# A change to a kernel

A Trainium2 kernel in Tile for eight cores. Each change is traced through the code before it is run; then its result is given, and at the end why.

## The inputs

From the reference program:

~~~python
kernel_name = 'mk_macaron_d1_jaxref_r8_5de910'
_drawn_inputs = setup_float32
def setup_float32(seed: int=0):
    np.random.seed(seed)
    _w = jnp.asarray
    def _L0_attn_setup():
        import jax, jax.numpy as jnp
        import numpy as np
        BATCH, SEQ, D_MODEL, STATE_DIM = (8, 256, 128, 128)
        def _cayley_circulant_eigenvalues(a_params, n):
            half_n = n // 2
            a_full = jnp.zeros((n,), dtype=a_params.dtype)
            a_full = a_full.at[1:half_n].set(a_params[:half_n - 1])
            a_full = a_full.at[half_n + 1:].set(-a_params[:half_n - 1][::-1])
            omega = jnp.fft.fft(a_full).imag
            w2 = omega * omega
            denom = 1.0 + w2
            return ((1.0 - w2) / denom + 1j * (-2.0 * omega / denom)).astype(jnp.complex64)
        key = jax.random.key(0)
        k1, k2, k3, k4 = jax.random.split(key, 4)
        u = jax.random.normal(k1, (BATCH, SEQ, D_MODEL), dtype=jnp.float32)
        a_params = jax.random.normal(k2, (STATE_DIM // 2,), dtype=jnp.float32) * 0.1
        B_w = jax.random.normal(k3, (STATE_DIM, D_MODEL), dtype=jnp.float32) / np.sqrt(D_MODEL).astype(np.float32)
        C_w = jax.random.normal(k4, (D_MODEL, STATE_DIM), dtype=jnp.float32) / np.sqrt(STATE_DIM).astype(np.float32)
        D = jnp.zeros((D_MODEL,), dtype=jnp.float32)
        return {'u': u, 'a_params': a_params, 'B_w': B_w, 'C_w': C_w, 'D': D}
    _L0_attn_in = _L0_attn_setup()
    def _L0_ffn_setup():
        import jax, jax.numpy as jnp
        import numpy as np
        B, S, D = (4, 256, 128)
        E = 8
        F = 512
        T = B * S
        CAP = 160
        key = jax.random.key(0)
        k1, k2, k3, k4 = jax.random.split(key, 4)
        inputs = jax.random.normal(k1, (B, S, D), dtype=jnp.float32)
        gate_w = jax.random.normal(k2, (D, E), dtype=jnp.float32) / np.sqrt(D)
        w1 = jax.random.normal(k3, (E, D, F), dtype=jnp.float32) / np.sqrt(D)
        w2 = jax.random.normal(k4, (E, F, D), dtype=jnp.float32) / np.sqrt(F)
        return {'inputs': inputs, 'gate_w': gate_w, 'w1': w1, 'w2': w2}
    _L0_ffn_in = _L0_ffn_setup()
    _d = {'L0_attn_u': _L0_attn_in['u'], 'L0_attn_a_params': _L0_attn_in['a_params'], 'L0_attn_B_w': _L0_attn_in['B_w'], 'L0_attn_C_w': _L0_attn_in['C_w'], 'L0_attn_D': _L0_attn_in['D'], 'L0_ffn_gate_w': _L0_ffn_in['gate_w'], 'L0_ffn_w1': _L0_ffn_in['w1'], 'L0_ffn_w2': _L0_ffn_in['w2']}
    _x0 = _d['L0_attn_u']
    _d['L0_attn_u'] = jax.random.normal(jax.random.fold_in(jax.random.key(0), 1), (8, 512, 128), dtype=_x0.dtype)
    del _x0
    return _d
def setup_float32(seed=0):
    import zlib
    import numpy as np
    out = dict(_drawn_inputs(seed))
    spreads = {'L0_attn_D': (0.0, 0.8)}
    factors = {}
    for name, (base, spread) in spreads.items():
        noise = np.random.default_rng([zlib.crc32(name.encode()), seed]).standard_normal(out[name].shape)
        drawn = base * np.exp(spread * noise) if base else spread * noise
        out[name] = jnp.asarray(drawn.astype(out[name].dtype))
    for name, factor in factors.items():
        out[name] = (out[name] * factor).astype(out[name].dtype)
    return out
def setup_inputs():
    return {k: jnp.asarray(v).astype(jnp.bfloat16) for k, v in setup_float32(0).items()}
~~~

## The kernel

This version passes the check below. Parts that the changes do not touch are left out, as marked.

~~~python
from contextlib import ExitStack
import ml_dtypes
# ... lines 3 to 8 stand in the diff
ALU = mybir.AluOpType
AF = mybir.ActivationFunctionType
AX = mybir.AxisListType
CAP = 160
NE = 8
STEP = CAP + 1
def input_shard_spec():
    m = ("core_a", "core_b", "hbm")
# ... lines 17 to 21 left out
def _consts():
    i = np.arange(128)
    ident = np.eye(128)
    tri = (i[:, None] <= i[None, :]).astype(np.float64)
# ... lines 26 to 39 left out
    q2 = np.concatenate([qim, -qre], 1)
# ... lines 41 to 61 left out
    fa = np.concatenate([ssin, gs, w8, pt], 1).astype(np.float32).view(ml_dtypes.bfloat16)
    b16 = lambda *x: np.concatenate(x, 1).astype(ml_dtypes.bfloat16)
    bf = np.ascontiguousarray(np.concatenate([b16(a2m, slot), fa, b16(a2, tri, swap)], 1)).view(np.float32)
# ... lines 65 to 68 left out
class Bank:
    def __init__(self):
        self.tile = None
        self.left = 0
        self.use = {}
    def f32(self):
        return self.tile[:]
    def bf(self):
        return self.tile[:].bitcast(BF)
class Plan:
# ... lines 79 to 86 left out
    def op(self, eng, dur, fn, r=(), w=(), acc=(), lat=0.0, boost=0.0, own=0.0, also=(), after=()):
        o = K()
        o.also, o.own = dict(also), own
        o.eng, o.fn, o.lat, o.boost = eng, fn, lat, boost
        o.dur = dur if isinstance(dur, dict) else {e: dur for e in eng}
        o.i = len(self.ops)
        o.deps, o.at = set(), 0.0
        for t in tuple(r):
            assert t in self.writers or t in self.avail, t
            o.deps |= set(self.writers.get(t, ()))
            o.at = max(o.at, self.avail.get(t, 0.0))
        for t in w:
            o.deps |= set(self.writers.get(t, ())) | set(self.readers.get(t, ()))
        for t in r:
            self.readers.setdefault(t, []).append(o.i)
        for t in w:
            self.writers.setdefault(t, []).append(o.i)
        for t in acc:
            self.writers.setdefault(t, []).append(o.i)
        o.after = set()
        for t in after:
            o.after |= set(self.writers[t])
        o.after -= o.deps
        o.banks = [t for t in {*r, *w, *acc} if isinstance(t, Bank)]
        for b in o.banks:
            b.left += 1
        self.ops.append(o)
    def run(self, t0, tiles, filler):
# ... lines 115 to 120 left out
        rank = [0.0] * n
# ... lines 122 to 124 left out
        free = {e: t0 for e in "VAGPS"}
# ... lines 126 to 129 left out
        waiting = {o.i: len(o.deps | o.after) for o in ops}
        ready = {i for i in todo if not waiting[i]}
        last_pe = t0
        while todo:
            cand = []
            for i in ready:
                o = ops[i]
                fresh = [b for b in o.banks if b.tile is None]
# ... lines 138 to 150 left out
                _, t, e = min(opts)
                cand.append((t, -rank[i] - o.own, i, e))
            assert cand, "out of banks"
            t, _, i, e = min(cand)
            here = sorted((r_, t_, i_) for t_, r_, i_, e_ in cand if e_ == e and t_ < t + self.WAIT)
            _, tj, j = here[0]
            if tj <= t + self.LOOK:
                t, i = tj, j
            else:
                fit = [(r_, t_, i_) for r_, t_, i_ in here if t_ + ops[i_].dur[e] <= tj + 0.08]
                if fit:
                    _, t, i = fit[0]
# ... lines 163 to 189 left out
def kernel(tc, ins, outs):
    nc = tc.nc
    V, A, G, PE = nc.vector, nc.scalar, nc.gpsimd, nc.tensor
# ... lines 193 to 196 left out
    with ExitStack() as es:
        pool = es.enter_context(tc.sbuf_pool(name="sb", bufs=1))
        pp = es.enter_context(tc.psum_pool(name="ps", bufs=1))
        def T(shape, dt, name):
            return pool.tile(shape, dt, name=name)
        bank_tiles = [pp.tile([128, 512], F32, name=f"bank{k}") for k in range(8)]
        pfill = bank_tiles.pop()
        B = {}
        for s in (0, 1):
            B["m", s] = T([128, 8, 4], BF, f"mall{s}")
            B["c", s] = T([128, 8, 8], BF, f"call{s}")
            B["ya", s] = T([128, 8, 128], BF, f"ya{s}")
            B["yb", s] = T([128, 2, 128], BF, f"yb{s}")
        for h in range(2):
# ... lines 211 to 222 stand in the diff
        ms.enter_context(tc.manual_schedule())
        x0 = T([128, 4, 128], BF, "x0")
        cb32 = T([128, bfc.shape[1]], F32, "cb")
        cb = cb32[:].bitcast(BF)
        gate = T([128, 8], BF, "gate")
        ap_ = T([64, 1], BF, "ap_")
        ptt = T([128, 16], F32, "ptt")
        NA = 128 + 2 * CAP
        NB = NA + 2 * 298
        dum = T([128, 512], BF, "dum")
        V.memset(dum[:], 0.0)
        ident_ = T([128, 128], BF, "ident")
        cen_ = T([128, 128], BF, "cen")
        ident, cen = ident_[:], cen_[:]
        G.memset(ident, 0.0)
        G.affine_select(out=ident, in_=ident, compare_op=ALU.not_equal, fill=1.0, base=0, pattern=[[-1, 128]],
                        channel_multiplier=1)
        pid = V.partition_id()
        nc.sync.dma_start(out=x0[:], in_=ins["L0_attn_u"][0, :, :].rearrange("(c p) f -> p c f", c=4))
        nc.sync.dma_start(out=cb32[:, 0:NB // 2], in_=d_bf[:, 0:NB // 2])
        nc.sync.dma_start(out=ap_[:], in_=ins["L0_attn_a_params"][:].rearrange("(p a) -> p a", a=1))
        nc.scalar.dma_start(out=gate[:], in_=ins["L0_ffn_gate_w"][:, :])
        A.preload_act_table_set("natural_log_exp_and_others")
        w1r = T([128, 512], BF, "w1r")
        nc.sync.dma_start(out=w1r[:], in_=ins["L0_ffn_w1"][0, :, :])
        nc.sync.dma_start(out=cb32[:, NB // 2:], in_=d_bf[:, NB // 2:])
        w2 = T([128, 4, 128], BF, "w2")
        bw = T([128, 128], BF, "bw")
# ... lines 251 to 256 left out
        a2, tri, swap = (cb[:, NB + 128 * q:NB + 128 * q + 128] for q in range(3))
        fa = cb[:, NA:NB].bitcast(F32)
# ... lines 259 to 263 left out
        ones = T([128, 128], BF, "ones")
        V.memset(ones[:], 1.0)
        eps = T([128, 1], F32, "eps")
        V.memset(eps[:], 1e-5)
        one = T([128, 1], F32, "one")
# ... lines 269 to 271 left out
        E = T([128, 2, 130], F32, "E")
        V.memset(E[:, 0, 0:1], 1.0)
        V.memset(E[:, 1, 0:1], 0.0)
        prefb = T([128, 8], BF, "prefb")
        car = T([128, 4], F32, "car")
        V.memset(car[:, 0:1], 0.0)
        V.tensor_scalar(cen, ident, -1.0 / 128, None, op0=ALU.add)
        def fill(n, w=256):
            for _ in range(n):
                PE.matmul(pfill[:, 0:w], lhsT=dum[:, 0:128], rhs=dum[:, 0:w], start=True, stop=True)
        R = Plan({"x0": 2.62, "cb1": 2.0, "gate": 2.7, "fa": 3.5, "ap": 3.5, "cb2": 3.5, "w1r": 4.0, "cb3": 4.4, "const": 0.5})
        E_ = {"V": V, "A": A, "G": G, "P": PE}
        def v(dur, fn, r=(), w=(), boost=0.0):
            R.op("V", dur, lambda e: fn(), r, w, boost=boost)
        def a(dur, fn, r=(), w=(), boost=0.0):
            R.op("A", dur, lambda e: fn(), r, w, boost=boost)
        def g(dur, fn, r=(), w=(), lat=0.0):
            R.op("G", dur, lambda e: fn(), r, w, lat=lat)
        def p(dur, fn, r=(), w=(), acc=(), boost=0.0):
            R.op("P", dur, lambda e: fn(), r, w, acc, boost=boost)
# ... lines 292 to 297 stand in the diff
            def fn():
                inc = cc.remote_dma_broadcast_einops(dst, src, remote_sem=cc.sems[sem], repeat=pat, **kw)
                cc.wait_inc(cc.sems[sem], inc, acquire=[dst])
            R.op("G", 0.12, lambda e: fn(), r, w, lat=dur_lat, own=30.0)
        ident16_ = T([128, 128], F16, "ident16")
        ident16 = ident16_[:]
        a(0.16, lambda: A.copy(ident16, ident), ["cb1"], ["id16"])
        ghi = T([128, 8], BF, "ghi")
        glo = T([128, 8], BF, "glo")
        pg = Bank()
        p(0.02, lambda: mm(pg.f32()[:, 0:8], cen, gate[:]), ["cb1", "gate"], [pg])
        v(0.07, lambda: V.tensor_copy(ghi[:], pg.f32()[:, 0:8]), [pg], ["ghi"])
        v(0.08, lambda: V.tensor_tensor(glo[:], pg.f32()[:, 0:8], ghi[:], op=ALU.subtract), [pg, "ghi"], ["glo"])
        v(0.07, lambda: V.tensor_copy(ptt[:], fa[:, bass.ds(pid * 16 + 170, 16)]), ["fa"], ["ptt"])
        v(0.07, lambda: V.tensor_copy(prefb[:], ptt[:, 8:16]), ["ptt"], ["prefb"])
        def late(name, key, dst, src, lat=2.3, own=1.0):
            R.op("G", 0.05, lambda e: G.memset(key, 0.0), ["me0"], ["g" + name], own=own)
            R.op("S", 0.42, lambda e: nc.sync.dma_start(out=dst, in_=src), ["g" + name], [name], lat=lat, own=own)
# ... lines 316 to 328 left out
        def table_level(k):
            w = 1 << k
            cm, sm = E[:, 0, w:w + 1], E[:, 1, w:w + 1]
            t1 = T([128, 2, w], F32, f"et{k}")
            prev = [f"Ec{k}", f"Es{k}"]
            if k < 3:
                d = 0.13 + 0.001 * w
                v(d, lambda: V.tensor_scalar(t1[:], E[:, :, 1:1 + w], cm, None, op0=ALU.mult), prev, [f"et{k}"])
                v(d, lambda: V.scalar_tensor_tensor(E[:, 0, w + 1:w + 1 + w], E[:, 1, 1:1 + w], sm, t1[:, 0, :],
                                                    op0=ALU.mult, op1=ALU.subtract, reverse1=True),
                  prev + [f"et{k}"], [f"Ec{k + 1}"], boost=1.6)
                v(d, lambda: V.scalar_tensor_tensor(E[:, 1, w + 1:w + 1 + w], E[:, 0, 1:1 + w], sm, t1[:, 1, :],
                                                    op0=ALU.mult, op1=ALU.add), prev + [f"et{k}"], [f"Es{k + 1}"])
# ... lines 342 to 348 stand in the diff
                  [f"et{k}", f"eu{k}"], [f"Ec{k + 1}"])
                g(d, lambda: G.tensor_tensor(E[:, 1, w + 1:w + 1 + w], t1[:, 1, :], t2[:, 0, :], op=ALU.add),
                  [f"et{k}", f"eu{k}"], [f"Es{k + 1}"])
        for k in range(7):
            table_level(k)
        tabT = T([128, 2, 128], BF, "tabT")
        tab = T([128, 256], BF, "tab")
        rot = T([128, 128], F32, "rot")
        r1 = T([128, 128], F32, "r1")
        bc8 = lambda x: x.unsqueeze(2).to_broadcast([128, 4, 8])
        b4 = lambda x: x.unsqueeze(1).to_broadcast([128, 4, 8])
        def route(M):
# ... lines 361 to 368 left out
            mx = T([128, 4], F32, f"mx{s}")
# ... lines 370 to 375 left out
            v(0.1, lambda: V.tensor_tensor(eq[:], l(), bc8(mx[:]), op=ALU.is_equal), [M.pl, f"mx{s}"], [f"eq{s}"])
            v(0.1, lambda: V.tensor_tensor(eqw[:], eq[:], w8, op=ALU.mult), [f"eq{s}", "fa"], [f"eqw{s}"])
            v(0.1, lambda: V.tensor_reduce(me[:], eqw[:], axis=AX.X, op=ALU.max), [f"eqw{s}"], [f"me{s}"], boost=6)
            send(0.33, 4 * s + 1, B["m", s][:], me[:], [f"me{s}"], [f"mall{s}", f"sent{s}"])
            v(0.1, lambda: V.tensor_tensor(mask[:], w8, bc8(me[:]), op=ALU.is_equal), [f"me{s}"], [f"mask{s}"])
            def count():
                with nc.allow_low_precision("small exact counts"):
                    V.tensor_reduce(cnt[:], mask[:].rearrange("p c e -> p e c"), axis=AX.X, op=ALU.add)
            v(0.1, count, [f"mask{s}"], [f"cnt{s}"])
            send(0.33, 4 * s + 2, B["c", s][:], cnt[:], [f"cnt{s}"], [f"call{s}"])
            pv = Bank()
            toks = [M.fin_tokk(c) for c in range(4)]
            def pvf():
                for c in range(4):
                    mm(pv.f32()[:, 128 * c:128 * c + 128], M.fin_tok(c), cen)
            p(0.28, pvf, toks, [pv])
            pw = M.pl
            if M.fresh:
                pw = Bank()
                def pwf():
                    for c in range(4):
                        o = pw.f32()[:, 8 * c:8 * c + 8]
                        mm(o, M.fin_tok(c), ghi[:], True, False)
                        mm(o, M.fin_tok(c), glo[:], False, True)
                p(0.45, pwf, toks, [pw])
            var = T([128, 4], F32, f"var{s}")
            sq = T([128, 128], F32, f"sq{s}")
            rs = T([128, 4], F32, f"rs{s}")
            for c in range(4):
                a(0.28, lambda c=c: A.activation(sq[:], pv.f32()[:, 128 * c:128 * c + 128], AF.Square,
                                                 accum_out=var[:, c:c + 1]), [pv], [f"var{s}{c}"])
            a(0.19, lambda: A.activation(rs[:], var[:], AF.Ln, scale=1.0 / 128, bias=eps[:]),
              [f"var{s}{c}" for c in range(4)], [f"lnv{s}"])
            a(0.1, lambda: A.activation(rs[:], rs[:], AF.Exp, scale=-0.5), [f"lnv{s}"], [f"rs{s}"])
            lw = lambda: pw.f32()[:, 0:32].rearrange("p (c e) -> p c e", c=4)
            mxw, mk = mx, f"mx{s}"
            if M.fresh:
                mxw, mk = T([128, 4], F32, f"mxw{s}"), f"mxw{s}"
                v(0.1, lambda: V.tensor_reduce(mxw[:], lw(), axis=AX.X, op=ALU.max), [pw], [mk])
            dl = T([128, 4, 8], F32, f"dl{s}")
            w = M.w = T([128, 4], F32, f"w{s}")
            v(0.1, lambda: V.tensor_tensor(dl[:], lw(), bc8(mxw[:]), op=ALU.subtract), [pw, mk], [f"dl{s}"])
            v(0.1, lambda: V.tensor_tensor(dl[:], dl[:], bc8(rs[:]), op=ALU.mult), [f"dl{s}", f"rs{s}"], [f"dm{s}"])
            a(0.12, lambda: A.activation(dl[:], dl[:], AF.Exp), [f"dm{s}"], [f"de{s}"])
            v(0.1, lambda: V.tensor_reduce(w[:], dl[:], axis=AX.X, op=ALU.add), [f"de{s}"], [f"w1{s}"])
            v(0.08, lambda: V.reciprocal(w[:], w[:]), [f"w1{s}"], [f"w2{s}"])
            v(0.08, lambda: V.scalar_tensor_tensor(w[:], w[:], 0.5, rs[:], op0=ALU.mult, op1=ALU.mult),
              [f"w2{s}", f"rs{s}"], [f"w{s}"])
        def expert(M, sizes, na, ng):
            s = M.s
            m = T([128, 32], BF, f"mem{s}")
            cs = T([128, 32], BF, f"cs{s}")
            sl = T([128, 16, 2], BF, f"sl{s}")
            pz = Bank()
            v(0.14, lambda: V.tensor_scalar(m[:], B["m", s][:].rearrange("p r c -> p (r c)"), eid8, None,
                                            op0=ALU.is_equal), [f"mall{s}", "ptt"], [f"m{s}"])
            p(0.03, lambda: mm(pz.f32()[:, 0:32], a2m, m[:], True, False), [f"m{s}", "cb2"], [pz])
            v(0.12, lambda: V.tensor_tensor_scan(cs[:], m[:], zero32[:], 0.0, op0=ALU.add, op1=ALU.add),
              [f"m{s}"], [f"cs{s}"])
            p(0.03, lambda: mm(pz.f32()[:, 0:32], ones[:], cs[:], False, True), [f"cs{s}"], [pz])
            v(0.1, lambda: V.tensor_scalar(sl[:].rearrange("p a b -> p (a b)"), pz.f32()[:, 0:32], -8192.0, None,
# ... lines 437 to 446 stand in the diff
                a = order[g0]
                assert order[g0:g0 + n] == tuple(range(a, a + 2 * n, 2))
                return sl[:, a:a + 2 * n - 1:2, :]
            def gather(t, g0, key, span):
                def fn():
                    for jj in span:
                        j = 2 * order[g0 + jj // 2] + jj % 2
                        mm(px.f32()[:, 0:CAP], M.chunk(j // 4, j % 4), t[:, jj // 2, :, jj % 2], False, q[0] == 15)
# ... lines 455 to 458 left out
            g0 = 0
            for i, n in enumerate(sizes):
                t = T([128, n, CAP, 2], BF, f"oh{s}_{i}")
                v(0.065 + 0.168 * n, lambda t=t, g0=g0, n=n: V.tensor_tensor(
                    t[:], slot.unsqueeze(1).to_broadcast([128, n, CAP, 2]),
                    pairs(g0, n).unsqueeze(2).to_broadcast([128, n, CAP, 2]), op=ALU.is_equal),
                  [f"sl{s}", "cb2"], [f"oh{s}{i}"], boost=0.6 * (len(sizes) - i))
# ... lines 466 to 471 stand in the diff
                    for i in range(4):
                        t = T([128, 2, CAP, 2], BF, f"ohr{s}_{i}")
                        V.tensor_tensor(t[:], slot.unsqueeze(1).to_broadcast([128, 2, CAP, 2]),
                                        sl[:, 8 + 2 * i:10 + 2 * i, :].unsqueeze(2).to_broadcast([128, 2, CAP, 2]),
                                        op=ALU.is_equal)
# ... lines 477 to 483 stand in the diff
            for i in range(na):
                t = T([128, 1, CAP, 2], BF, f"oha{s}_{i}")
                d2 = T([128, 1, CAP, 2], BF, f"d2{s}_{i}")
                for j in range(2):
                    a(0.32, lambda j=j, d2=d2, g0=g0: A.activation(d2[:, 0, :, j], slot1, AF.Square, scale=-1.0,
                                                                  bias=pairs(g0, 1)[:, 0, j:j + 1]),
                      [f"sl{s}", "cb2"], [f"d2{s}{i}{j}"])
                for j in range(2):
                    a(0.32, lambda j=j, d2=d2, t=t: A.activation(t[:, 0, :, j], d2[:, 0, :, j], AF.Relu, scale=-1.0,
                                                                 bias=one[:]), [f"d2{s}{i}{j}"], [f"oha{s}{i}{j}"])
# ... lines 494 to 516 left out
            gr = T([128, 4], F16, f"gr{s}")
            v(0.07, lambda: V.tensor_scalar(t8[:, :, 8], M.me[:], -float(STEP), None, op0=ALU.mult), [f"me{s}"], [f"t9{s}"])
            v(0.11, lambda: V.scalar_tensor_tensor(t8[:, :, 0:8], po3(), float(STEP), M.mask[:], op0=ALU.min, op1=ALU.mult),
              [po, f"mask{s}", f"rest{s}"], [f"t8{s}"])
            def red():
                with nc.allow_low_precision("exact integers"):
                    V.tensor_reduce(gr[:], t8[:], axis=AX.X, op=ALU.add)
            v(0.1, red, [f"t8{s}", f"t9{s}"], [f"gr{s}"])
            pb = Bank()
            def pbf():
                for c in range(4):
                    o = pb.f32()[:, 128 * c:128 * c + 128]
                    mm(o, gr[:, c:c + 1].to_broadcast([128, 128]), ident16)
            p(0.27, pbf, [f"gr{s}", "id16"], [pb])
            gb = T([128, 512], F16, f"gb{s}")
            copy(0.48, 0.6, gb[:], lambda: pb.f32(), [pb], [f"gb{s}"], boost=2.2)
            st = M.st = [T([128, 512], BF, f"st{s}_{k}") for k in range(10)]
            std = T([128, 512], BF, f"std{s}")
            def stf(e, k):
                if e == "V":
                    V.tensor_scalar(st[k][:], gb[:], gs[:, k:k + 1], None, op0=ALU.is_equal)
                else:
                    A.activation(std[:], gb[:], AF.Square, scale=-1.0, bias=gs[:, k:k + 1])
                    A.activation(st[k][:], std[:], AF.Relu, scale=-1.0, bias=one[:])
            for k in range(10):
                R.op("AV", {"A": 1.37, "V": 0.263}, lambda e, k=k: stf(e, k), [f"gb{s}", "fa"], [f"st{s}{k}"],
                     boost=0.22 * (9 - k))
# ... lines 544 to 546 left out
            for half in range(2):
# ... lines 548 to 551 left out
                def relu(e, half=half, ph=ph):
                    src = ph.f32()[:, 0:2 * CAP].rearrange("p (b s) -> p b s", b=2)
# ... lines 554 to 561 left out
            py, py2 = Bank(), Bank()
            for half in range(2):
                def yf(half=half):
# ... lines 565 to 577 left out
        def combine(M, c, pc):
            s = M.s
            left = [10]
            def part(ks):
                for k in ks:
                    rhs = B["ya", s][:, k, :] if k < 8 else B["yb", s][:, k - 8, :]
                    mm(pc.f32()[:, 0:128], M.st_tok(k, c), rhs, left[0] == 10, left[0] == 1)
                    left[0] -= 1
            for ks in ([(k,) for k in range(10)] if c == 0 else [range(8), range(8, 10)]):
                p(0.066 * len(ks), lambda ks=ks: part(ks), [f"st{s}{k}" for k in ks] + [f"ya{s}" if ks[0] < 8 else f"yb{s}"],
                  [], [pc], boost=0.3 * (3 - c))
        M0 = K()
        M0.s, M0.fresh = 0, False
        def send_x0(h):
            inc = cc.remote_dma_broadcast_einops(
                B["x", 0, h][:], x0[:, 2 * h:2 * h + 2, :].rearrange("p c d -> p (c d)"), remote_sem=cc.sems[12 * h],
                repeat="R p f -> S p R f")
            cc.wait_inc(cc.sems[12 * h], inc, acquire=[B["x", 0, h][:]])
        R.op("G", 0.12, lambda e: send_x0(0), ["x0"], acc=["xall0", "xallh0"], lat=1.9, own=30.0)
        xT0 = T([128, 4, 128], BF, "xT0")
        M0.tok = M0.fin_tok = lambda c: xT0[:, c, :]
        M0.tokk = M0.fin_tokk = lambda c: f"xT0{c // 2}"
        M0.chunk = lambda r, c: B["x", 0, c // 2][:, r, 128 * (c % 2):128 * (c % 2) + 128]
        M0.st_tok = lambda k, c: M0.st[k][:, 128 * c:128 * c + 128]
        M0.pl = Bank()
        for half in range(2):
            q = Bank()
            def tf(half=half, q=q):
                for c in range(2):
                    PE.transpose(q.bf()[:, 128 * c:128 * c + 128], x0[:, 2 * half + c, :], ident)
            p(0.22, tf, ["x0", "cb1"], [q])
            copy(0.26, 0.2, xT0[:, 2 * half:2 * half + 2, :],
                 lambda q=q: q.bf()[:, 0:256].rearrange("p (c n) -> p c n", c=2), [q], [f"xT0{half}"])
# ... lines 611 to 618 left out
        pw1 = Bank()
        p(0.43, lambda: mm(pw1.f32(), cen, w1r[:]), ["w1r", "cb1"], [pw1], boost=2)
        copy(0.48, 0.6, w1c[:].rearrange("p b a -> p (b a)"), lambda: pw1.f32(), [pw1], ["w1c"], boost=1)
        a(0.31, lambda: A.copy(tabT[:], E[:, :, 0:128]), [f"E{x}{k}" for x in "cs" for k in range(8)], ["tabT"])
        pt_ = Bank()
        def ttf():
            for h in range(2):
# ... lines 626 to 632 stand in the diff
        bcp = T([128, 128], F32, "bcp")
        bc = T([128, 128], F32, "bc")
        a(0.3, lambda: A.activation(bcp[:], bw[:], AF.Copy, scale=-1.0 / 128, accum_out=bsum[:]), ["bw"], ["bsum"])
        a(0.3, lambda: A.activation(bc[:], bw[:], AF.Identity, bias=bsum[:]), ["bsum"], ["bc"])
# ... lines 637 to 643 stand in the diff
        copy(0.16, 0.2, cwT[:], lambda: pcw.bf()[:, 0:128], [pcw], ["cwT"])
        pm = Bank()
        vrhs = T([128, 384], BF, "vrhs")
        p(0.55, lambda: mm(pm.f32()[:, 0:256], bc[:], q12), ["bc", "fq"], [], [pm])
        p(0.07, lambda: mm(pm.f32()[:, 256:384], cen, dd[:]), ["dd"], [], [pm])
        copy(0.37, 0.45, vrhs[:], lambda: pm.f32()[:, 0:384], [pm], ["vrhs"])
        pn = Bank()
        m12 = T([128, 2, 128], BF, "m12")
        def m12f():
            mm(pn.f32()[:, 0:128], p1, cwT[:])
            mm(pn.f32()[:, 128:256], p2, cwT[:])
        p(0.55, m12f, ["cwT", "fq"], [pn])
# ... lines 656 to 672 stand in the diff
        rs = T([128, 4], F32, "rss")
        xTs = [T([128, 128], BF, f"xTs{c}") for c in range(4)]
        pr = [T([128, 256], BF, f"prod{c}") for c in range(4)]
        pvb = [T([128, 384], BF, f"pvb{c}") for c in range(4)]
        hp = [T([128, 128], BF, f"hp{c}") for c in range(3)]
# ... lines 678 to 692 stand in the diff
            if c < 3:
                a(0.46, lambda: A.activation(pvb[c][:], pv.f32()[:, 0:384], AF.Copy, scale=rs[:, c:c + 1]),
                  [pv, f"rss{c}"], [f"pvb{c}"])
                v(0.2, lambda: V.tensor_tensor(pr[c][:], pvb[c][:, 0:256], tab[:], op=ALU.mult),
                  [f"pvb{c}", "tab"], [f"pr{c}"])
            else:
                v(0.4, lambda: V.scalar_tensor_tensor(pr[c][:], pv.f32()[:, 0:256], rs[:, c:c + 1], tab[:],
# ... lines 700 to 711 left out
            if c < 3:
                def glf(e):
                    if e == "A":
                        A.activation(gl[:, c:c + 1], pG.f32()[:, 127:128], AF.Identity, bias=car[:, c:c + 1])
                    else:
                        V.tensor_tensor(gl[:, c:c + 1], pG.f32()[:, 127:128], car[:, c:c + 1], op=ALU.add)
                R.op("AV", {"A": 0.12, "V": 0.07}, glf, [pG] + dep, [f"gl{c}"])
# ... lines 719 to 759 stand in the diff
        M1.later()
        pxf = Bank()
        xf = T([128, 4, 128], BF, "xf")
        def xff():
            for c in range(4):
                mm(pxf.f32()[:, 128 * c:128 * c + 128], M1.fin_tok(c), ident)
# ... lines 766 to 787 stand in the diff
                fill(int((gap - 0.08) / 0.107), 128)
            elif gap > 0.8:
                fill(int((gap - 0.25) / 0.14))
            elif gap > 0.18:
# ... lines 792 to 797 stand in the diff
~~~

## The check

Each version is built for the chip and then run in the instruction-level simulator with its race detector on. The run must end, and the outputs must be finite and agree with the reference within bounds. A version can fail by a data race, a semaphore race, a deadlock, NaN or inf, wrong values, a read of memory that it has not written, or a refusal by the build. The simulator fills memory that was never written with NaN and refuses most reads of bytes that still belong to an earlier tile. Tile gives a tile its slot at its first write; tiles of one tag take their slots in the order in which the code first writes them, while other ready work may be reordered; a deadlock over slots is found when the kernel is built.

## Change 1, to the kernel above

~~~diff
--- before.py
+++ after.py
@@ -3,6 +3,7 @@
 import numpy as np
 import concourse.bass as bass
 from concourse import mybir
+from concourse.libnrt import PhysicalAddress, get_dma_mask_from_physical, logical_to_physical_core_id
 BF = mybir.dt.bfloat16
 F32 = mybir.dt.float32
 F16 = mybir.dt.float16
@@ -211,12 +212,12 @@
             B["x", 0, h] = T([128, 8, 256], BF, f"xall0{h}")
         for c in range(4):
             B["x", 1, c] = T([128, 8, 128], BF, f"xall1{c}")
-        fin = [T([128, 8, 256], BF, f"fin{h}") for h in range(2)]
+        fin = [T([64, 8, 256], BF, f"fin{c}") for c in range(4)]
         cc = es.enter_context(
             tc.collective(
                 replica_groups=[list(range(8))],
                 shared_outs=[t[:] for t in B.values()] + [t[:] for t in fin],
-                sems=14,
+                sems=15,
             )
         )
         ms = es.enter_context(ExitStack())
@@ -292,6 +293,9 @@
         def copy(da, dv_, out_, src, r, w, boost=0.0):
             R.op("AV", {"A": da, "V": dv_},
                  lambda e: A.copy(out_, src()) if e == "A" else V.tensor_copy(out_, src()), r, w, boost=boost)
+        def scale(out_, src, by, r, w, da=0.3, dg=0.55):
+            R.op("AG", {"A": da, "G": dg}, lambda e: A.activation(out_, src, AF.Copy, scale=by) if e == "A" else
+                 G.tensor_scalar(out_, src, by, None, op0=ALU.mult), r, w)
         def mm(o, l, r, start=True, stop=True):
             PE.matmul(o, lhsT=l, rhs=r, start=start, stop=stop)
         def send(dur_lat, sem, dst, src, r, w, pat="R p f -> S p R f", **kw):
@@ -342,7 +346,7 @@
             else:
                 t2 = T([128, 2, w], F32, f"eu{k}")
                 d = 0.25 + 0.005 * w
-                a(0.19 + w / 700, lambda: A.activation(t1[:], E[:, :, 1:1 + w], AF.Copy, scale=cm), prev, [f"et{k}"])
+                scale(t1[:], E[:, :, 1:1 + w], cm, prev, [f"et{k}"], 0.19 + w / 700, d)
                 g(d, lambda: G.tensor_scalar(t2[:], E[:, :, 1:1 + w], sm, None, op0=ALU.mult), prev, [f"eu{k}"])
                 d = 0.14 + 0.0025 * w
                 g(d, lambda: G.tensor_tensor(E[:, 0, w + 1:w + 1 + w], t1[:, 0, :], t2[:, 1, :], op=ALU.subtract),
@@ -437,10 +441,14 @@
                                            op0=ALU.add), [pz], [f"sl{s}"])
             pf = Bank()
             full = T([1, 1], mybir.dt.int32, f"full{s}")
-            p(0.03, lambda: mm(pf.f32()[:, 0:1], ones[:], cs[:, 15:16]), [f"cs{s}"], [pf])
-            copy(0.1, 0.07, full[:], lambda: pf.f32()[0:1, 0:1], [pf], [f"full{s}"])
+            p(0.03, lambda: mm(pf.f32()[:, 0:16], ones[:], m[:, 0:16]), [f"m{s}"], [pf])
+            def fullf():
+                with nc.allow_low_precision("small exact counts"):
+                    V.tensor_reduce(full[:], pf.f32()[0:1, 0:16], axis=AX.X, op=ALU.add)
+            v(0.08, fullf, [pf], [f"full{s}"])
             px = Bank()
-            p(0.08, lambda: mm(px.f32()[:, 0:CAP], dum[:, 0:128], dum[:, 0:CAP], True, False), [f"cs{s}"], [], [px])
+            p(0.08, lambda: mm(px.f32()[:, 0:CAP], M.chunk(0, 0), dum[:, 0:CAP], True, False), [f"m{s}", f"xallh{s}"],
+              [], [px])
             q = [0]
             order = (0, 2, 4, 6, 1, 3, 5, 7)
             def pairs(g0, n):
@@ -466,6 +474,7 @@
                 tiles.append((t, g0, n))
                 g0 += n
             def rest():
+                fill(5 if s else 4, 128)
                 n = nc.values_load(full[0:1, 0:1], engines=[mybir.EngineType.DVE, mybir.EngineType.PE], min_val=0,
                                    max_val=2048, skip_runtime_bounds_check_because="a count over 2048 tokens")
                 with tc.If(n < CAP):
@@ -477,7 +486,7 @@
                         for jj in range(4):
                             j = 16 + 4 * i + jj
                             mm(px.f32()[:, 0:CAP], M.chunk(j // 4, j % 4), t[:, jj // 2, :, jj % 2], False, False)
-            R.op("P", 0.42, lambda e: rest(), [px, f"full{s}"], [f"rest{s}"], [px], also={"V": 0.38},
+            R.op("P", 0.63, lambda e: rest(), [px, f"full{s}"], [f"rest{s}"], [px], also={"V": 0.2},
                  after=[f"oh{s}{i}" for i in range(len(sizes))] + [f"xall{s}"])
             for i, (t, first, n) in enumerate(tiles):
                 gather(t, first, f"oh{s}{i}", range(2 * n))
@@ -626,7 +635,7 @@
                 PE.transpose(pt_.bf()[:, 128 * h:128 * h + 128], tabT[:, h, :], ident)
         p(0.13, ttf, ["tabT"], [pt_])
         copy(0.26, 0.25, tab[:], lambda: pt_.bf()[:, 0:256], [pt_], ["tab"])
-        a(0.3, lambda: A.activation(r1[:], ident, AF.Copy, scale=E[:, 0, 128:129]), ["Ec7"], ["r1"])
+        scale(r1[:], ident, E[:, 0, 128:129], ["Ec7"], ["r1"])
         v(0.26, lambda: V.scalar_tensor_tensor(rot[:], swap, E[:, 1, 128:129], r1[:], op0=ALU.mult, op1=ALU.add),
           ["Es7", "r1", "cb3"], ["rot"])
         bsum = T([128, 1], F32, "bsum")
@@ -637,7 +646,7 @@
         dd = T([128, 128], BF, "dd")
         dvf = T([128, 1], F32, "dvf")
         g(0.13, lambda: G.tensor_copy(dvf[:], dv[:]), ["dv"], ["dvf"])
-        a(0.3, lambda: A.activation(dd[:], ident, AF.Copy, scale=dvf[:]), ["dvf"], ["dd"])
+        scale(dd[:], ident, dvf[:], ["dvf"], ["dd"])
         pcw = Bank()
         cwT = T([128, 128], F32, "cwT")
         p(0.07, lambda: PE.transpose(pcw.bf()[:, 0:128], cw[:], ident), ["cw"], [pcw])
@@ -656,17 +665,16 @@
         copy(0.27, 0.33, m12[:].rearrange("p a b -> p (a b)"), lambda: pn.f32()[:, 0:256], [pn], ["m12"])
         expert(M0, (1, 2, 1, 2), 1, 1)
         x1 = [T([128, 128], BF, f"x1_{c}") for c in range(4)]
-        x2 = [T([128, 128], BF, f"x2_{c}") for c in range(4)]
-        xT1 = T([128, 512], BF, "xT1")
+        xx = T([128, 2, 512], BF, "xx")
         M1 = K()
         M1.s, M1.fresh = 1, True
-        M1.tok = lambda c: xT1[:, 128 * c:128 * c + 128]
+        M1.tok = lambda c: xx[:, 0, 128 * c:128 * c + 128]
         M1.tokk = lambda c: f"xT1{c}"
-        xs = xT1[:].rearrange("d (p c) -> d p c", c=4)
-        M1.fin_tok = lambda c: xs[:, :, c]
+        pairs_ = lambda x: x.rearrange("d (q t) -> d t q", t=2)
+        M1.fin_tok = lambda c: pairs_(xx[:, 0, 128 * c:128 * c + 128])
         M1.fin_tokk = lambda c: f"xT1{c}"
         M1.chunk = lambda r, c: B["x", 1, c][:, r, :]
-        M1.st_tok = lambda k, c: M1.st[k][:].rearrange("q (p c) -> q p c", c=4)[:, :, c]
+        M1.st_tok = lambda k, c: pairs_(M1.st[k][:, 128 * c:128 * c + 128])
         M1.pl = Bank()
         stt = T([128, 4, 6], F32, "bst")
         mv = T([128, 4, 2], F32, "mv")
@@ -678,15 +686,20 @@
         gl = T([128, 4], F32, "gl")
         hh = [T([128, 2, 128], BF, f"hh{c}") for c in range(4)]
         incs = []
-        def block(c):
-            pc, q, pv, pG, py, q2 = (Bank() for _ in range(6))
+        def rstd(lo, hi):
+            n = range(lo, hi)
+            a(0.19, lambda: A.activation(rs[:, lo:hi], mv[:, lo:hi, 1], AF.Ln, bias=eps[:]), [f"mv{c}" for c in n], [f"ln{lo}"])
+            a(0.1, lambda: A.activation(rs[:, lo:hi], rs[:, lo:hi], AF.Exp, scale=-0.5), [f"ln{lo}"], [f"rss{c}" for c in n])
+        def start(c):
+            pc = Bank()
             combine(M0, c, pc)
             v(0.27, lambda: V.scalar_tensor_tensor(x1[c][:], pc.f32()[:, 0:128], M0.w[:, c:c + 1], x0[:, c, :],
                                                    op0=ALU.mult, op1=ALU.add), [pc, "w0", "x0"], [f"x1{c}"])
             v(0.2, lambda: V.bn_stats(stt[:, c, :], x1[c][:]), [f"x1{c}"], [f"bn{c}"])
             v(0.08, lambda: V.bn_aggr(mv[:, c, :], stt[:, c, :]), [f"bn{c}"], [f"mv{c}"])
-            a(0.19, lambda: A.activation(rs[:, c:c + 1], mv[:, c, 1:2], AF.Ln, bias=eps[:]), [f"mv{c}"], [f"ln{c}"])
-            a(0.1, lambda: A.activation(rs[:, c:c + 1], rs[:, c:c + 1], AF.Exp, scale=-0.5), [f"ln{c}"], [f"rss{c}"])
+            rstd(c, c + 1)
+        def block(c):
+            q, pv, pG, py, q2 = (Bank() for _ in range(5))
             p(0.07, lambda: PE.transpose(q.bf()[:, 0:128], x1[c][:], ident), [f"x1{c}"], [q])
             copy(0.16, 0.13, xTs[c][:], lambda: q.bf()[:, 0:128], [q], [f"xTs{c}"])
             p(0.2, lambda: mm(pv.f32()[:, 0:384], xTs[c][:], vrhs[:]), [f"xTs{c}", "vrhs"], [pv])
@@ -719,41 +732,48 @@
             if c < 3:
                 a(0.25, lambda: A.activation(hp[c][:], pG.f32()[:, 0:128], AF.Identity, bias=car[:, c:c + 1]),
                   [pG] + ([f"car{c}"] if c else ["const"]), [f"hp{c}"])
-                v(0.2, lambda: V.tensor_tensor(hh[c][:], hp[c][:].unsqueeze(1).to_broadcast([128, 2, 128]), tabT[:],
-                                               op=ALU.mult), [f"hp{c}", "tabT"], [f"hh{c}"])
+                R.op("VG", {"V": 0.2, "G": 0.62}, lambda e: E_[e].tensor_tensor(
+                    hh[c][:], hp[c][:].unsqueeze(1).to_broadcast([128, 2, 128]), tabT[:], op=ALU.mult),
+                     [f"hp{c}", "tabT"], [f"hh{c}"])
             else:
               v(0.4, lambda: V.scalar_tensor_tensor(
                 hh[c][:], pG.f32()[:, 0:128].unsqueeze(1).to_broadcast([128, 2, 128]), car[:, c:c + 1], tabT[:],
                 op0=ALU.add, op1=ALU.mult), [pG, "tabT"] + ([f"car{c}"] if c else ["const"]), [f"hh{c}"])
-            p(0.07, lambda: mm(py.f32()[:, 0:128], ident, x1[c][:], True, False), [f"x1{c}", f"tri{c}"], [py])
-            p(0.07, lambda: mm(py.f32()[:, 0:128], ident, pvb[c][:, 256:384], False, False), [f"pvb{c}"], [py])
+            o0, o1 = (slice(128, 256), slice(0, 128)) if c < 3 else (slice(0, 128),) * 2
+            p(0.07, lambda: mm(py.f32()[:, o0], ident, x1[c][:], True, False), [f"x1{c}", f"tri{c}"], [py])
+            p(0.07, lambda: mm(py.f32()[:, o0], ident, pvb[c][:, 256:384], False, False), [f"pvb{c}"], [py])
             def yf():
                 for h in range(2):
-                    mm(py.f32()[:, 0:128], hh[c][:, h, :], m12[:, h, :], False, h == 1)
-            p(0.13, yf, [f"hh{c}", "m12"], [py])
-            copy(0.16, 0.2, x2[c][:], lambda: py.f32()[:, 0:128], [py], [f"x2{c}"])
+                    mm(py.f32()[:, o0], hh[c][:, h, :], m12[:, h, :], False, h == 1)
+            def yft(q2):
+                for h in range(2):
+                    mm(q2.f32()[:, o1], m12[:, h, :], hh[c][:, h, :], False, h == 1)
+            if c < 3:
+                p(0.13, yf, [f"hh{c}", "m12"], [py])
+                q2 = py
+            p(0.07, lambda: mm(q2.f32()[:, o1], ident, xTs[c][:], True, False), [f"xTs{c}", f"tri{c}"], [q2])
+            p(0.07, lambda: mm(q2.f32()[:, o1], pvb[c][:, 256:384], ident, False, False), [f"pvb{c}"], [q2])
+            p(0.13, lambda: yft(q2), [f"hh{c}", "m12"], [q2], boost=0.5)
+            if c < 3:
+                copy(0.27, 0.33, xx[:, :, 128 * c:128 * c + 128],
+                     lambda: py.f32()[:, 0:256].rearrange("p (a b) -> p a b", a=2), [py], [f"x2{c}", f"xT1{c}"])
+            else:
+                copy(0.16, 0.2, xx[:, 0, 128 * c:128 * c + 128], lambda: q2.f32()[:, o1], [q2], [f"xT1{c}"])
+                p(0.13, yf, [f"hh{c}", "m12"], [py])
+                copy(0.16, 0.2, xx[:, 1, 128 * c:128 * c + 128], lambda: py.f32()[:, o0], [py], [f"x2{c}"])
             def bx():
                 incs.append(cc.remote_dma_broadcast_einops(
-                    B["x", 1, c][:], x2[c][:], remote_sem=cc.sems[4], repeat="R p f -> S p R f"))
+                    B["x", 1, c][:], xx[:, 1, 128 * c:128 * c + 128], remote_sem=cc.sems[4], repeat="R p f -> S p R f"))
                 if len(incs) == 4:
                     cc.wait_inc(cc.sems[4], sum(incs), acquire=[B["x", 1, k][:] for k in range(4)])
             later = lambda: R.op("G", 0.12, lambda e: bx(), [f"x2{c}"] + (["me1"] if c == 3 else []), own=1.0,
-                                 acc=["xall1", "xallh1"] if c < 2 else ["xall1"], lat=1.2)
+                                 acc=["xall1", "xallh1"], lat=1.2)
             if c < 3:
                 later()
             else:
                 M1.later = later
-            if c < 3:
-                p(0.07, lambda: PE.transpose(q2.bf()[:, 0:128], x2[c][:], ident), [f"x2{c}"], [q2])
-                copy(0.16, 0.13, xT1[:, 128 * c:128 * c + 128], lambda: q2.bf()[:, 0:128], [q2], [f"xT1{c}"])
-            else:
-                p(0.07, lambda: mm(q2.f32()[:, 0:128], ident, xTs[c][:], True, False), [f"xTs{c}", f"tri{c}"], [q2])
-                p(0.07, lambda: mm(q2.f32()[:, 0:128], pvb[c][:, 256:384], ident, False, False), [f"pvb{c}"], [q2])
-                def yft():
-                    for h in range(2):
-                        mm(q2.f32()[:, 0:128], m12[:, h, :], hh[c][:, h, :], False, h == 1)
-                p(0.13, yft, [f"hh{c}", "m12"], [q2], boost=0.5)
-                copy(0.16, 0.2, xT1[:, 128 * c:128 * c + 128], lambda: q2.f32()[:, 0:128], [q2], [f"xT1{c}"])
+        for c in range(4):
+            start(c)
         for c in range(4):
             block(c)
         route(M1)
@@ -766,22 +786,13 @@
         p(0.27, xff, [f"xT1{c}" for c in range(4)], [pxf])
         a(0.48, lambda: A.copy(xf[:].rearrange("p c d -> p (c d)"), pxf.f32()), [pxf], ["xf"])
         expert(M1, (1, 2, 1, 2), 1, 1)
-        finc = []
-        x3 = [T([128, 2, 128], BF, f"x3{h}") for h in range(2)]
+        x3 = [T([128, 128], BF, f"x3{c}") for c in range(4)]
         for c in range(4):
             pc = Bank()
             combine(M1, c, pc)
             v(0.27, lambda c=c, pc=pc: V.scalar_tensor_tensor(
-                x3[c // 2][:, c % 2, :], pc.f32()[:, 0:128], M1.w[:, c:c + 1], xf[:, c, :], op0=ALU.mult, op1=ALU.add),
-              [pc, "w1", "xf"], [f"x3{c}"])
-            def bf_(c=c):
-                finc.append(cc.remote_dma_broadcast_einops(
-                    fin[c // 2][:, :, 128 * (c % 2):128 * (c % 2) + 128], x3[c // 2][:, c % 2, :],
-                    remote_sem=cc.sems[8 if c < 2 else 11], repeat="R p f -> S p R f"))
-                if c % 2:
-                    cc.wait_inc(cc.sems[8 if c < 2 else 11], finc[c - 1] + finc[c], acquire=[fin[c // 2][:]])
-            R.op("G", 0.12, lambda e, f=bf_: f(), [f"x3{c}"], [f"snt{c}"], acc=[f"fin{c // 2}"], lat=1.4, own=30.0,
-                 after=[f"snt{c - 1}"] if c else [])
+                x3[c][:], pc.f32()[:, 0:128], M1.w[:, c:c + 1], xf[:, c, :], op0=ALU.mult, op1=ALU.add),
+              [pc, "w1", "xf"], [f"x3{c}"], boost=0.3 * (3 - c))
         fill(9)
         def filler(gap, t):
             if t < 8.2:
@@ -792,6 +803,21 @@
                 fill(int((gap - 0.06) / 0.072), 128)
         R.run(2.45, bank_tiles, filler)
         ms.close()
-        dst = out.rearrange("r (p c) f -> p r (c f)", c=4)
-        for h in range(2):
-            nc.sync.dma_start(out=dst[:, :, 256 * h:256 * h + 256], in_=fin[h][:])
+        sem_of = (8, 11, 13, 14)
+        for arm in tc.SwitchCoreId([mybir.EngineType.Pool], n=256):
+            rank = arm.logical % 8
+            slot_of = arm.node_id_4 & 1
+            first = arm.logical - rank
+            phys = [logical_to_physical_core_id(first + r, slot_of, trn_type="TRN2") for r in range(8)]
+            masks = [get_dma_mask_from_physical(q, phys[0]) for q in phys]
+            to = PhysicalAddress.from_phys(phys[0])
+            for c in range(4):
+                for t in range(2):
+                    cc.remote_dma(fin[c][:, rank, 128 * t:128 * t + 128], x3[c][64 * t:64 * t + 64, :], remote_sem=cc.sems[sem_of[c]],
+                                  pid=to.pnc, routing_id=to.rid, dma_engine_mask=masks[rank])
+            if rank == 0:
+                for c in range(4):
+                    cc.wait_inc(cc.sems[sem_of[c]], 2 * sum(bin(m).count("1") for m in masks), acquire=[fin[c][:]])
+        dst = out.rearrange("r (c q t) f -> c q r (t f)", c=4, t=2)
+        for c in range(4):
+            nc.sync.dma_start(out=dst[c], in_=fin[c][:])
~~~

### Trace

1. The hunks in order.
 - The import adds the physical-core helpers.
 - `fin` becomes four `[64, 8, 256]` tiles, and `sems` goes from 14 to 15.
 - A `scale` helper lets A or G run the table multiply, `r1` and `dd`.
 - `full` becomes a matmul over `m[:, 0:16]` plus a V reduce. The opening `px` matmul takes `M.chunk(0, 0)` as weights.
 - `rest` gets a `fill`.
 - `x2` and `xT1` merge into `xx [128, 2, 512]`, and `fin_tok` and `st_tok` become pair-ordered.
 - `start(c)` is split from `block(c)`, `hh` may run on G, and `py` and `q2` share a bank for c<3.
 - `x3` becomes four tiles. The final broadcast becomes `cc.remote_dma` to rank 0 inside `SwitchCoreId`, with four output DMAs.

2. `scale`. Can G legally take these operands? `E`, `t1`, `r1`, `dd`, `ident` and `dvf` are all SBUF tiles, and the GpSimd bar concerns PSUM alone. `cm` and `dvf[:]` are `[128, 1]` fp32, the form that `t2` already gives to G. The tokens `prev`, `Ec7` and `dvf` name the writers, and `ident` is written before the plan starts. Closed.

3. `full`. Before, `cs[:, 15:16]` was an inclusive scan over columns 0..15, summed over partitions by `ones`. Now each `pf[0, j]` is the partition sum of column j, and V adds the sixteen. The totals match. The int32 output of the add sits under `allow_low_precision`, and V reads one PSUM input. The token `m{s}` covers the matmul.

4. The opening `px` matmul. Could 0 times NaN enter through `M.chunk(0, 0)`? For s=0 the chunk is `B["x", 0, 0]`, and `send_x0(0)` puts its wait under `xallh0`, which is now a dependency. For s=1 all four `bx` operations carry `acc=["xall1", "xallh1"]`. The matmul therefore follows the fourth, whose `len(incs) == 4` branch waits for `sum(incs)` and acquires all four tiles. The weights are finite, `dum` is zero, and `px` starts at zero.

5. `rest`. `fill(5 if s else 4, 128)` writes only `pfill`, popped from the bank list, with `start=True`. Nothing in the lines shown reads it.

6. `start` and `block`. Does any token come after its reader? `start(c)` registers `x1{c}` and, through `rstd(c, c+1)`, `rss{c}`. All four starts run before `block(0)`. For c=0, `mv[:, 0:1, 1]` is `[128, 1]`, as is `rs[:, 0:1]`, and c=3 is alike. `rstd` binds `lo` and `hi` as parameters, so no closure goes stale. Each combine already had its own `pc` bank, and V's read of `pc` into `x1` ends it.

7. The shared `py` bank. For c=0, o0 is columns 128..255 and o1 is 0..127. The second group's `start=True` clears bits for the whole 2 KiB bank; the Trainium skill's PSUM page says a `first_mm` clears bits and keeps data, and spoils a group that is still open. Is the o0 group still open then? All six operations name the bank in `w`, and each `w` depends on earlier writers: x1, pvb and `yf` finish o0 before xTs, pvb and `yft` open o1. Matmuls complete in program order. The data in o0 survives, so the 256-column copy reads two complete groups. `"p (a b) -> p a b"` puts o1 in `xx[:, 0]` and o0 in `xx[:, 1]`, matching `tok` and `bx`. For c=3, `q2` is its own bank, and the two copies write the two halves under `xT13` and `x23`.

8. `hh` on G reads `hp[c]` and `tabT`, both SBUF. The c=3 form, which reads PSUM, stays on V.

9. Token order at the end. `pairs_` maps column t·64+q to token 2q+t of chunk c. In chunk 0, row 0 is token 0, row 64 token 1, row 127 token 127. `xff`, `pvf`, `pwf` and `combine` all use this order, so `pc`, `w` and `xf` agree row by row. `st` columns stay natural within a chunk, because `pb[:, 128c+i]` is `gr[i, c]`, and `me` comes from `tok` order. `remote_dma` sends rows 64t..64t+63 to `fin[c][q, rank, 128t:128t+128]`. `out.rearrange("r (c q t) f -> c q r (t f)")` sends that to token 128c+2q+t. For c=3, t=1, q=63 it is 511. Shapes are `[64, 8, 256]` on both sides.

10. A stationary operand `[128, 2, 64]` has steps 1 and 2 along the partition. Dim 0 is still the partition dim, and the SBUF page allows later dims as element steps. It names 128 weights.

11. Semaphores. Indices 8, 11, 13 and 14 fit `sems=15`. Visible others are 0, 1, 2, 4, 5, 6 and 12; the left-out sends decide whether 13 has another user, and no printed line shows one. Each rank issues two DMAs per c, over the engines in `masks[rank]`. Rank 0 waits for `2 * sum(bin(m).count("1"))`, covering its own pair as well. Each c has one semaphore, so no count mixes chunks, and the full sum cannot be met early.

12. Output on rank 0. `wait_inc(..., acquire=[fin[c][:]])` marks `fin[c]` written, and `nc.sync.dma_start(out=dst[c], in_=fin[c][:])` reads the same tile outside the manual schedule, so it is ordered behind the wait. The sends read `x3[c]`, written by V under the same tracking.

13. Output on ranks 1 to 7. The old broadcast filled `fin` on every core. Now every destination is `phys[0]`, while all ranks still execute the output DMA. Their `fin` holds NaN, and their `out` receives it. Is this read counted? It fails only if the check compares every core's copy; rank 0 holds all eight rows of the result. The lines that name which copy is the output are not printed.

14. Weighing. The compute hunks close by tokens, bank order and the index map. The riskiest new access is the `fin[c]` read: on rank 0 the `wait_inc` sum closes it, while on the other ranks it delivers NaN to copies whose status is not shown. The routing is built consistently around one receiving core, which fits an output taken from rank 0. The forecast is a pass, with NaN from the other ranks as the main alternative.

Verdict before the run: it passes the check (chance of passing: 62 in 100).

### Result

The version was refused by the build.

~~~text
AssertionError: matmul: the stationary operand (lhsT) lowers to [[1024, 128], [1, 2], [2, 64]], which must be a [K, M] pattern with exactly one free dimension (got 3 dims including the partition dim); slice or rearrange lhsT so its free dims merge (the compiler back end: "RHS AP can only have one free dimension")
~~~

## Trying a fix

The message prints `lhsT` as `[[1024, 128], [1, 2], [2, 64]]` and allows one free dimension. A row of 1024 elements is one of `xx [128, 2, 512]`, so the operand is `M1.fin_tok(c)`. The added `pairs_` turns 128 columns into t with step 1 and q with step 2, which cannot merge. `pvf`, `pwf` and `xff` load it as weights. `M1.st_tok` has the same slip on `st` in `combine`. A repair can give 128 columns in one step and keep adjacent tokens paired in `fin`. Taking every second token of a 256-column half does both: row p of `x3[c]` is token 256(c//2)+2p+c%2. Its row half t then belongs in tile 2(c//2)+t, column half c%2, so the sends and their semaphores must follow, while `dst` stays.

~~~diff
--- before.py
+++ after.py
@@ -671,9 +671,9 @@
         M1.tok = lambda c: xx[:, 0, 128 * c:128 * c + 128]
         M1.tokk = lambda c: f"xT1{c}"
-        pairs_ = lambda x: x.rearrange("d (q t) -> d t q", t=2)
-        M1.fin_tok = lambda c: pairs_(xx[:, 0, 128 * c:128 * c + 128])
+        pick_ = lambda x, c: x.rearrange("d (h q t) -> d h q t", h=2, t=2)[:, c // 2, :, c % 2]
+        M1.fin_tok = lambda c: pick_(xx[:, 0, :], c)
         M1.fin_tokk = lambda c: f"xT1{c}"
         M1.chunk = lambda r, c: B["x", 1, c][:, r, :]
-        M1.st_tok = lambda k, c: pairs_(M1.st[k][:, 128 * c:128 * c + 128])
+        M1.st_tok = lambda k, c: pick_(M1.st[k][:], c)
         M1.pl = Bank()
         stt = T([128, 4, 6], F32, "bst")
@@ -814,5 +814,7 @@
             for c in range(4):
                 for t in range(2):
-                    cc.remote_dma(fin[c][:, rank, 128 * t:128 * t + 128], x3[c][64 * t:64 * t + 64, :], remote_sem=cc.sems[sem_of[c]],
+                    k, u = c - c % 2 + t, c % 2
+                    cc.remote_dma(fin[k][:, rank, 128 * u:128 * u + 128], x3[c][64 * t:64 * t + 64, :],
+                                  remote_sem=cc.sems[sem_of[k]],
                                   pid=to.pnc, routing_id=to.rid, dma_engine_mask=masks[rank])
             if rank == 0:
~~~

Both operands now lower to one free dimension of 128 columns with step 2. `pvf`, `pwf` and `xff` already depend on all four `xT1` tokens, so reading across two chunks is covered. Each `fin[k]` still receives two sends per rank on `sem_of[k]`, so rank 0's counts hold, and the landed token is 128k+2q+u, as `dst` expects. The main risk is a fault hidden by the refusal, above all the unwritten `fin` on ranks 1 to 7 or the new send. Chance of passing: 70 in 100.

The patched version read memory that it had not written, or went out of bounds.

~~~text
concourse.bass_interp.WorkerFailure: Worker process crashed during simulation: 2 (exit code 1), 3 (exit code 1), 4 (exit code 1), 5 (exit code 1), 6 (exit code 1), 7 (exit code 1), 8 (exit code 1)
Worker 2 raised RuntimeError: Attempt to read data for sbuf tensor fin0_122 (id: 20) accessed memory that's uninitialized
(The other workers' errors are in this exception's `raised`, and on stderr.)
~~~

### A second try, on top of the first

The first fault is gone: the build accepts both weight operands. The run shows a second one that the refusal had hidden. Workers 2 to 8 fail, worker 2 on a read of `fin0_122`; the shown text lists no failure of worker 1. Step 13 of the trace named the cause. Every `cc.remote_dma` goes to `phys[0]`, and the `wait_inc` stands under `rank == 0`, but the change leaves the four output DMAs after the join, where all eight cores read `fin[c]`. On ranks 1 to 7 nothing writes it. A repair has to let only the receiving core read `fin`. Moving the DMAs into the `rank == 0` arm does that and keeps the gather to one core. The switch names only Pool, so Pool must issue them; inside the arm each waits for its own count. Filling `fin` elsewhere with zeros would store a false result there.

~~~diff
--- before.py
+++ after.py
@@ -805,4 +805,5 @@
         ms.close()
         sem_of = (8, 11, 13, 14)
+        dst = out.rearrange("r (c q t) f -> c q r (t f)", c=4, t=2)
         for arm in tc.SwitchCoreId([mybir.EngineType.Pool], n=256):
             rank = arm.logical % 8
@@ -821,5 +822,4 @@
                 for c in range(4):
                     cc.wait_inc(cc.sems[sem_of[c]], 2 * sum(bin(m).count("1") for m in masks), acquire=[fin[c][:]])
-        dst = out.rearrange("r (c q t) f -> c q r (t f)", c=4, t=2)
-        for c in range(4):
-            nc.sync.dma_start(out=dst[c], in_=fin[c][:])
+                for c in range(4):
+                    G.dma_start(out=dst[c], in_=fin[c][:])
~~~

Ranks 1 to 7 no longer read `fin`, and on rank 0 the acquire orders each output DMA behind all sixteen sends to its tile. Those DMAs follow rank 0's own sends on Pool, so they hold back nothing that rank 0 must send. The main risk is that the check also reads `out` on the other cores, where it is now unwritten. Smaller risks are an ordinary DMA inside a switch arm and a wrong increment count. Chance of passing: 63 in 100.

The patched version passed the check.

The passing run confirms both repairs together, in the simulator and not on a chip. They cure the faults and keep the pair order and the gather to rank 0. Given up are the SP queue for the output DMAs and any write of `out` on ranks 1 to 7, which the check accepts. "so Pool must issue them" is too strong: the change chose the switch's engine list. "has to let only the receiving core read" is too: the old broadcast filled `fin` everywhere.

## Why change 1 failed

Two free dims merge only if the outer step equals the inner count times the inner step: here 64 × 2 = 128 would be needed and the outer step is 1. Before the change `xs[:, :, c]` was one dim of step 4 and count 128, and `M1.st_tok` took its columns the same way.

The second rule is the check's: a DMA may not read an SBUF tile that nothing has written on that core. Before the change the final broadcast filled `fin` on every core, and each core's `wait_inc` put its output DMAs behind the arrivals. After it, only rank 0 is a destination. On the other ranks no count could help, because nothing is ever sent to their `fin`, and a read of it after the join finds unwritten memory.

On a chip. The build refuses this version, so no program exists and nothing reaches a chip.

The trace in hindsight. Step 10 went wrong in resting on "the SBUF page allows later dims as element steps". That page describes engine operands in general. The step derived the two dims correctly, then assumed that the stationary side takes them. Comparing with the passing code's `xs[:, :, c]`, a single step, would have shown that the form of the operand was new. Step 14's "The compute hunks close by tokens, bank order and the index map" fell with step 10.

Step 13 found the unwritten `fin` but said that it fails only if the check compares every core's copy. The check also fails on the read itself, as the first try's run showed. Step 14's "it delivers NaN to copies whose status is not shown" is wrong for the same reason: the run ends at the read. The patched version leaves `out` unwritten on ranks 1 to 7 and passes.

Steps 4, 11 and 12 speak of `wait_inc` as if it waited itself. It only declares the count, and this core's later reads and writes of the acquired buffers wait; their conclusions stand.

To carry over. When a change rearranges a matmul's `lhsT`, write out its step and count pairs and check that the free dims merge into one. When it narrows a broadcast to one receiver, look for every core that still reads the buffer.
